# Loading ahead on the sync queue: the attention projection's load/store pair split into separate methods, and the first attention finish restructured

A Trainium2 kernel in raw Bass, reviewed for correctness before it was run.

## The reference

~~~python
import numpy as np
import jax
import jax.numpy as jnp
def _softmax(x, axis=-1):
    return jax.nn.softmax(x, axis=axis)
def _gelu(x):
    return jax.nn.gelu(x, approximate=True)
def _silu(x):
    return jax.nn.silu(x)
def _sigmoid(x):
    return jax.nn.sigmoid(x)
def _layernorm(x, axis=-1, eps=1e-05):
    m = jnp.mean(x, axis=axis, keepdims=True)
    v = jnp.var(x, axis=axis, keepdims=True)
    return (x - m) / jnp.sqrt(v + eps)
def _scatter_add(tgt, idx, src, axis=0):
    return tgt.at[idx].add(src)
def _segment_sum(src, seg, n):
    return jax.ops.segment_sum(src, seg, n)
kernel_name = 'mk_gnn_resnorm_d4_gnn_r8_e509a9'
def setup_inputs(seed: int=0):
    np.random.seed(seed)
    _w = jnp.asarray
    def _rec_inputs():
        import jax
        import jax.numpy as jnp
        _gk = jax.random.key(seed)
        x = -0.0002117 + 1 * jax.random.normal(jax.random.fold_in(_gk, 1), (6250, 256), jnp.float32)
        _s = jax.random.randint(jax.random.fold_in(_gk, 2), (50000,), 0, 6250, jnp.int32)
        _d = jax.random.randint(jax.random.fold_in(_gk, 3), (50000,), 0, 6250, jnp.int32)
        _loop = jnp.arange(6250, dtype=jnp.int32)
        src = jnp.concatenate([_s, _d, _loop])
        dst = jnp.concatenate([_d, _s, _loop])
        _o = jnp.argsort(dst, stable=True)
        src = src[_o]
        dst = dst[_o]
        edge_type_16 = jax.random.randint(jax.random.fold_in(_gk, 13), (106250,), 0, 16, jnp.int32)
        edge_weight1 = jax.random.uniform(jax.random.fold_in(_gk, 14), (106250, 1), jnp.float32, 0.0, 0.999998)
        return (x, src, dst, edge_type_16, edge_weight1)
    x, src, dst, edge_type_16, edge_weight1 = _rec_inputs()
    def _L0_gnn_setup():
        import jax, jax.numpy as jnp
        import numpy as np
        NEG_SLOPE = 0.2
        N_NODES = 12500
        N_EDGES = 200000
        IN_CH = 256
        HEADS = 4
        OUT_CH = 64
        key = jax.random.key(seed)
        k1, k2, k3, k4, k5 = jax.random.split(key, 5)
        x = jax.random.normal(k1, (N_NODES, IN_CH), dtype=jnp.float32)
        edge_index = jax.random.randint(k2, (2, N_EDGES), 0, N_NODES, dtype=jnp.int64)
        W = jax.random.normal(k3, (IN_CH, HEADS * OUT_CH), dtype=jnp.float32) / np.sqrt(IN_CH)
        att_src = jax.random.normal(k4, (HEADS, OUT_CH), dtype=jnp.float32) / np.sqrt(OUT_CH)
        att_dst = jax.random.normal(k5, (HEADS, OUT_CH), dtype=jnp.float32) / np.sqrt(OUT_CH)
        bias = jnp.zeros((HEADS * OUT_CH,), dtype=jnp.float32)
        return {'graph_node_features': x, 'edge_index': edge_index, 'W': W, 'att_src': att_src, 'att_dst': att_dst, 'bias': bias}
    _L0_gnn_all = _L0_gnn_setup()
    _L0_gnn_in = {k: v for k, v in _L0_gnn_all.items() if k in ('W', 'att_src', 'att_dst', 'bias')}
    del _L0_gnn_all
    def _L1_gnn_setup():
        import jax, jax.numpy as jnp
        import numpy as np
        N_NODES = 12500
        N_EDGES = 37500
        DIM = 256
        LN_EPS = 1e-05
        key = jax.random.key(seed)
        ks = jax.random.split(key, 4)
        scale = 1.0 / np.sqrt(DIM)
        h = jax.random.normal(ks[0], (N_NODES, DIM), dtype=jnp.float32)
        edge_index = jax.random.randint(ks[1], (2, N_EDGES), 0, N_NODES, dtype=jnp.int64)
        W1 = jax.random.normal(ks[2], (DIM, DIM), dtype=jnp.float32) * scale
        b1 = jnp.zeros((DIM,), dtype=jnp.float32)
        W2 = jax.random.normal(ks[3], (DIM, DIM), dtype=jnp.float32) * scale
        b2 = jnp.zeros((DIM,), dtype=jnp.float32)
        eps = jnp.zeros((), dtype=jnp.float32)
        gamma = jnp.ones((DIM,), dtype=jnp.float32)
        beta = jnp.zeros((DIM,), dtype=jnp.float32)
        return {'h': h, 'edge_index': edge_index, 'W1': W1, 'b1': b1, 'W2': W2, 'b2': b2, 'eps': eps, 'gamma': gamma, 'beta': beta}
    _L1_gnn_all = _L1_gnn_setup()
    _L1_gnn_in = {k: v for k, v in _L1_gnn_all.items() if k in ('W1', 'b1', 'W2', 'b2', 'eps', 'gamma', 'beta')}
    del _L1_gnn_all
    def _L2_gnn_setup():
        import jax, jax.numpy as jnp
        import numpy as np
        N, E = (6250, 100000)
        H, C_IN, C_HID, C_OUT = (4, 256, 64, 64)
        NEG_SLOPE = 0.2
        def leaky_relu(x, s=NEG_SLOPE):
            return jnp.where(x >= 0, x, s * x)
        def gat_conv(x, src, dst, W, att_src, att_dst, bias, n_nodes):
            Hh, Cc = (att_src.shape[1], att_src.shape[2])
            h = (x @ W).reshape(n_nodes, Hh, Cc)
            a_src = (h * att_src).sum(-1)
            a_dst = (h * att_dst).sum(-1)
            alpha = leaky_relu(a_src[src] + a_dst[dst])
            m = jax.ops.segment_max(alpha, dst, num_segments=n_nodes)
            e = jnp.exp(alpha - m[dst])
            denom = jax.ops.segment_sum(e, dst, num_segments=n_nodes)
            w = e / jnp.clip(denom, 1e-16)[dst]
            out = jax.ops.segment_sum(w[:, :, None] * h[src], dst, num_segments=n_nodes)
            return out.reshape(n_nodes, Hh * Cc) + bias
        key = jax.random.key(seed)
        ks = jax.random.split(key, 10)
        glorot = lambda k, shp: jax.random.normal(k, shp, jnp.float32) * np.sqrt(2.0 / (shp[0] + shp[-1]))
        return {'x': jax.random.normal(ks[0], (N, C_IN), jnp.float32), 'edge_index': jax.random.randint(ks[1], (2, E), 0, N, jnp.int32), 'W1': glorot(ks[2], (C_IN, H * C_HID)), 'att_src1': glorot(ks[3], (1, H, C_HID)), 'att_dst1': glorot(ks[4], (1, H, C_HID)), 'b1': jnp.zeros((H * C_HID,), jnp.float32), 'W2': glorot(ks[5], (H * C_HID, H * C_OUT)), 'att_src2': glorot(ks[6], (1, H, C_OUT)), 'att_dst2': glorot(ks[7], (1, H, C_OUT)), 'b2': jnp.zeros((H * C_OUT,), jnp.float32)}
    _L2_gnn_all = _L2_gnn_setup()
    _L2_gnn_in = {k: v for k, v in _L2_gnn_all.items() if k in ('W1', 'att_src1', 'att_dst1', 'b1', 'W2', 'att_src2', 'att_dst2', 'b2')}
    del _L2_gnn_all
    def _L3_gnn_setup():
        import jax, jax.numpy as jnp
        import numpy as np
        N_NODES = 2500
        N_EDGES = 40000
        NUM_RELS = 16
        IN_FEAT = 256
        OUT_FEAT = 256
        key = jax.random.key(seed)
        k_h, k_w, k_n, k_s, k_d, k_r = jax.random.split(key, 6)
        h = jax.random.normal(k_h, (N_NODES, IN_FEAT), dtype=jnp.float32)
        weight = jax.random.normal(k_w, (NUM_RELS, IN_FEAT, OUT_FEAT), dtype=jnp.float32)
        norm = jax.random.uniform(k_n, (N_EDGES, 1), dtype=jnp.float32)
        src = jax.random.randint(k_s, (N_EDGES,), 0, N_NODES, dtype=jnp.int32)
        dst = jax.random.randint(k_d, (N_EDGES,), 0, N_NODES, dtype=jnp.int32)
        rel_type = jax.random.randint(k_r, (N_EDGES,), 0, NUM_RELS, dtype=jnp.int32)
        return {'h': h, 'weight': weight, 'norm': norm, 'src': src, 'dst': dst, 'rel_type': rel_type}
    _L3_gnn_all = _L3_gnn_setup()
    _L3_gnn_in = {k: v for k, v in _L3_gnn_all.items() if k in ('weight',)}
    del _L3_gnn_all
    return {'x': x, 'src': src, 'dst': dst, 'edge_type_16': edge_type_16, 'edge_weight1': edge_weight1, 'L0_gnn_W': _L0_gnn_in['W'], 'L0_gnn_att_src': _L0_gnn_in['att_src'], 'L0_gnn_att_dst': _L0_gnn_in['att_dst'], 'L0_gnn_bias': _L0_gnn_in['bias'], 'L1_gnn_W1': _L1_gnn_in['W1'], 'L1_gnn_b1': _L1_gnn_in['b1'], 'L1_gnn_W2': _L1_gnn_in['W2'], 'L1_gnn_b2': _L1_gnn_in['b2'], 'L1_gnn_eps': _L1_gnn_in['eps'], 'L1_gnn_gamma': _L1_gnn_in['gamma'], 'L1_gnn_beta': _L1_gnn_in['beta'], 'L2_gnn_W1': _L2_gnn_in['W1'], 'L2_gnn_att_src1': _L2_gnn_in['att_src1'], 'L2_gnn_att_dst1': _L2_gnn_in['att_dst1'], 'L2_gnn_b1': _L2_gnn_in['b1'], 'L2_gnn_W2': _L2_gnn_in['W2'], 'L2_gnn_att_src2': _L2_gnn_in['att_src2'], 'L2_gnn_att_dst2': _L2_gnn_in['att_dst2'], 'L2_gnn_b2': _L2_gnn_in['b2'], 'L3_gnn_weight': _L3_gnn_in['weight']}
def reference(x, src, dst, edge_type_16, edge_weight1, L0_gnn_W, L0_gnn_att_src, L0_gnn_att_dst, L0_gnn_bias, L1_gnn_W1, L1_gnn_b1, L1_gnn_W2, L1_gnn_b2, L1_gnn_eps, L1_gnn_gamma, L1_gnn_beta, L2_gnn_W1, L2_gnn_att_src1, L2_gnn_att_dst1, L2_gnn_b1, L2_gnn_W2, L2_gnn_att_src2, L2_gnn_att_dst2, L2_gnn_b2, L3_gnn_weight):
    import jax
    import jax.numpy as jnp
    def _L0_gnn_ref(graph_node_features, edge_index, W, att_src, att_dst, bias):
        import jax, jax.numpy as jnp
        import numpy as np
        NEG_SLOPE = 0.2
        N_NODES = 12500
        N_EDGES = 200000
        IN_CH = 256
        HEADS = 4
        OUT_CH = 64
        x = graph_node_features
        N = x.shape[0]
        H, C = att_src.shape
        x_lin = (x @ W).reshape(N, H, C)
        a_src = jnp.einsum('nhc,hc->nh', x_lin, att_src)
        a_dst = jnp.einsum('nhc,hc->nh', x_lin, att_dst)
        loop = jnp.arange(N, dtype=edge_index.dtype)
        src = jnp.concatenate([edge_index[0], loop])
        dst = jnp.concatenate([edge_index[1], loop])
        alpha = jax.nn.leaky_relu(a_src[src] + a_dst[dst], NEG_SLOPE)
        amax = jax.ops.segment_max(alpha, dst, num_segments=N)
        amax = jnp.where(jnp.isfinite(amax), amax, 0.0)
        ex = jnp.exp(alpha - amax[dst])
        denom = jax.ops.segment_sum(ex, dst, num_segments=N)
        alpha_n = ex / (denom[dst] + 1e-16)
        msg = x_lin[src] * alpha_n[:, :, None]
        out = jax.ops.segment_sum(msg, dst, num_segments=N)
        return out.reshape(N, H * C) + bias
    def _L1_gnn_ref(h, edge_index, W1, b1, W2, b2, eps, gamma, beta):
        import jax, jax.numpy as jnp
        import numpy as np
        N_NODES = 12500
        N_EDGES = 37500
        DIM = 256
        LN_EPS = 1e-05
        src, dst = (edge_index[0], edge_index[1])
        agg = jax.ops.segment_sum(h[src], dst, num_segments=h.shape[0])
        z = (1.0 + eps) * h + agg
        z = jax.nn.relu(z @ W1 + b1) @ W2 + b2
        r = z + h
        mu = jnp.mean(r, axis=-1, keepdims=True)
        var = jnp.mean(jnp.square(r - mu), axis=-1, keepdims=True)
        ln = (r - mu) * jax.lax.rsqrt(var + LN_EPS) * gamma + beta
        return jax.nn.relu(ln)
    def _L2_gnn_ref(x, edge_index, W1, att_src1, att_dst1, b1, W2, att_src2, att_dst2, b2):
        import jax, jax.numpy as jnp
        import numpy as np
        N, E = (6250, 100000)
        H, C_IN, C_HID, C_OUT = (4, 256, 64, 64)
        NEG_SLOPE = 0.2
        def leaky_relu(x, s=NEG_SLOPE):
            return jnp.where(x >= 0, x, s * x)
        def gat_conv(x, src, dst, W, att_src, att_dst, bias, n_nodes):
            Hh, Cc = (att_src.shape[1], att_src.shape[2])
            h = (x @ W).reshape(n_nodes, Hh, Cc)
            a_src = (h * att_src).sum(-1)
            a_dst = (h * att_dst).sum(-1)
            alpha = leaky_relu(a_src[src] + a_dst[dst])
            m = jax.ops.segment_max(alpha, dst, num_segments=n_nodes)
            e = jnp.exp(alpha - m[dst])
            denom = jax.ops.segment_sum(e, dst, num_segments=n_nodes)
            w = e / jnp.clip(denom, 1e-16)[dst]
            out = jax.ops.segment_sum(w[:, :, None] * h[src], dst, num_segments=n_nodes)
            return out.reshape(n_nodes, Hh * Cc) + bias
        n = x.shape[0]
        loops = jnp.arange(n, dtype=edge_index.dtype)
        src = jnp.concatenate([edge_index[0], loops])
        dst = jnp.concatenate([edge_index[1], loops])
        h1 = gat_conv(x, src, dst, W1, att_src1, att_dst1, b1, n)
        h1 = jax.nn.relu(h1)
        out = gat_conv(h1, src, dst, W2, att_src2, att_dst2, b2, n)
        return out
    def _L3_gnn_ref(h, weight, norm, src, dst, rel_type):
        import jax, jax.numpy as jnp
        import numpy as np
        N_NODES = 2500
        N_EDGES = 40000
        NUM_RELS = 16
        IN_FEAT = 256
        OUT_FEAT = 256
        transformed = jnp.einsum('ni,rio->rno', h, weight)
        msg = transformed[rel_type, src] * norm
        out = jax.ops.segment_sum(msg, dst, num_segments=h.shape[0])
        return out
    edge_index = jnp.stack([src, dst])
    x = _layernorm(x + _L0_gnn_ref(x, edge_index, L0_gnn_W, L0_gnn_att_src, L0_gnn_att_dst, L0_gnn_bias), axis=-1)
    x = _layernorm(x + _L1_gnn_ref(x, edge_index, L1_gnn_W1, L1_gnn_b1, L1_gnn_W2, L1_gnn_b2, L1_gnn_eps, L1_gnn_gamma, L1_gnn_beta), axis=-1)
    x = _layernorm(x + _L2_gnn_ref(x, edge_index, L2_gnn_W1, L2_gnn_att_src1, L2_gnn_att_dst1, L2_gnn_b1, L2_gnn_W2, L2_gnn_att_src2, L2_gnn_att_dst2, L2_gnn_b2), axis=-1)
    x = _layernorm(x + _L3_gnn_ref(x, L3_gnn_weight, edge_weight1, src, dst, edge_type_16), axis=-1)
    return x
_drawn_inputs = setup_inputs
def setup_inputs(seed=0):
    import zlib
    import numpy as np
    out = dict(_drawn_inputs(seed))
    spreads = {'L0_gnn_bias': (0.0, 0.1),
     'L1_gnn_b1': (0.0, 0.702),
     'L1_gnn_b2': (0.0, 0.41),
     'L1_gnn_gamma': (1.0, 0.2),
     'L1_gnn_beta': (0.0, 0.1),
     'L2_gnn_b1': (0.0, 0.1),
     'L2_gnn_b2': (0.0, 0.1)}
    factors = {'L2_gnn_att_dst1': 3.524, 'L2_gnn_att_src2': 4.429, 'L2_gnn_att_dst2': 8.0}
    for name, (base, spread) in spreads.items():
        noise = np.random.default_rng([zlib.crc32(name.encode()), seed]).standard_normal(out[name].shape)
        drawn = base * np.exp(spread * noise) if base else spread * noise
        out[name] = jnp.asarray(drawn.astype(out[name].dtype))
    for name, factor in factors.items():
        out[name] = (out[name] * factor).astype(out[name].dtype)
    return out
~~~

## The kernel before

This version passed the check below.

Parts that the change does not touch are left out, as marked.

~~~python
from contextlib import ExitStack
import concourse.bass as bass
from concourse import mybir
FP32 = mybir.dt.float32
BF16 = mybir.dt.bfloat16
I32 = mybir.dt.int32
U32 = mybir.dt.uint32
ALU = mybir.AluOpType
ACT = mybir.ActivationFunctionType
AX = mybir.AxisListType
ENG = mybir.EngineType
P = 128
NODES, EDGES, DIM = 6250, 106250, 256
HEADS, CH = 4, 64
RELS = 16
BLOCKS = -(-NODES // P)
LAST = NODES - (BLOCKS - 1) * P
PADN = BLOCKS * P
TILES = -(-EDGES // P)
TAIL = EDGES - (TILES - 1) * P
STEPS = TILES + BLOCKS - 1
K = 15
BATCHES = -(-STEPS // K)
STEPP = BATCHES * K
CHUNKS = -(-STEPP // P)
CPAD = CHUNKS * P
SLOTS = 3
RING = 5
HC = CH + 3
ROW = HEADS * HC
GROUP = 7
GROUPS = BLOCKS // GROUP
BIG = 1.0e30
NOWHERE = 1 << 20
LN_EPS = 1e-5
SLOPE = 0.2
SKIP = "block numbers are counts of 48 comparisons, so 0..48"
def flat(ap):
    return ap.rearrange("p a b -> p (a b)")
class Memory(ExitStack):
# ... lines 41 to 43 left out
    def sb(self, name, shape, dtype):
        return self.enter_context(self.nc.sbuf_tensor(f"sb_{name}", shape, dtype))
    def ps(self, name, shape):
        return self.enter_context(self.nc.psum_tensor(f"ps_{name}", shape, FP32))
# ... lines 48 to 59 left out
def lay_out_walk(nc, sem, g, src, dst, etype, weight):
    W = 3 * P + 1
    tab = nc.dram_tensor("edge_table", [TILES + 1, W], I32).ap()
    wtab = nc.dram_tensor("weight_table", [TILES + 1, P], FP32).ap()
    full = (TILES - 1) * P
    with Memory(nc) as sb:
# ... lines 66 to 101 left out
        NARR = 7
        with nc.Block() as block:
            @block.gpsimd
            def _(pool):
# ... lines 106 to 109 left out
                pool.iota(thr[:, :], [[0, 1]], base=P, channel_multiplier=P,
                          allow_small_or_imprecise_dtypes=True).then_inc(const, 1)
                pool.iota(pid[:, :], [[0, 1]], base=0, channel_multiplier=1,
                          allow_small_or_imprecise_dtypes=True).then_inc(const, 1)
                pool.iota(sidx[:, :], [[1, CPAD + 1]], base=-1, channel_multiplier=0,
                          allow_small_or_imprecise_dtypes=True).then_inc(const, 1)
                pool.iota(sid[:, :], [[P, CHUNKS]], base=0, channel_multiplier=1,
                          allow_small_or_imprecise_dtypes=True).then_inc(const, 1)
                pool.iota(g.iota_f[:, :], [[1, P]], base=0, channel_multiplier=0,
                          allow_small_or_imprecise_dtypes=True).then_inc(const, 1)
                pool.iota(g.iota_p[:, :], [[0, 1]], base=0, channel_multiplier=1,
                          allow_small_or_imprecise_dtypes=True).then_inc(const, 1)
                pool.memset(g.ones[:, :], 1.0).then_inc(const, 1)
                pool.memset(g.ident[:, :], 0.0).then_inc(const, 1)
# ... lines 124 to 137 left out
            def _(sp):
# ... lines 139 to 170 left out
                for h in range(HEADS):
                    sp.dma_start(g.marks[:, h, :].rearrange("(c p) e -> p c e", p=P), mrow[:, :, :])\
                        .then_inc(stored, 16)
                sp.dma_start(g.places.rearrange("(c p) e -> p c e", p=P), dlb[:, :, :])\
                    .then_inc(stored, 16)
                sp.wait_ge(stored, 16 * (HEADS + 1))
            @block.tensor
            def _(pe):
# ... lines 179 to 199 left out
                for a in range(NARR):
                    for c in range(CHUNKS):
                        if n >= 2:
                            pe.wait_ge(saved, n - 1)
                        nc.tensor.transpose(p_tr[:, n % 2, 0:P], arr[:, a, c, :], g.ident[:, :])\
                            .then_inc(turned, 1)
                        n += 1
            @block.scalar
            def _(act):
                n = 0
                for a in range(NARR):
                    out = (g.rows, g.rel_rows, g.place, g.edge_w, g.follows, g.starts, g.ends)[a]
                    for c in range(CHUNKS):
                        z = min((c + 1) * P, STEPP)
                        n += 1
                        act.wait_ge(turned, n)
                        act.activation(out[:, c * P:z], p_tr[:, (n - 1) % 2, 0:z - c * P],
                                       ACT.Copy).then_inc(saved, 1)
# ... lines 218 to 277 left out
        with nc.Block() as block:
# ... lines 279 to 302 left out
            def _(pe):
                for c in range(CHUNKS):
# ... lines 305 to 307 left out
                    for i in range(2):
                        last = nc.tensor.matmul(p_first[:, i * P:(i + 1) * P], ones[:, :],
                                                diags[:, i, :], start=True, stop=True)
                    last.then_inc(gt, 1)
def load_nodes(nc, sem, g, x):
# ... lines 313 to 325 left out
FROM = 1
def free_at(c, k):
    return c * GROUP + (max(k - 1, 0) + FROM)
def through(c, k):
    return c * GROUP + (k + 1 + FROM)
class Projection:
    PARTS = ((0, GROUP // 2 + 1), (GROUP // 2 + 1, GROUP))
    H66 = CH + 2
    def __init__(self, nc, sem, sb, g, tag, y, W, att_src, att_dst, y_done=None, p_t=None):
# ... lines 335 to 340 left out
        self.yT = sb.sb(f"{tag}_yt", [P, 2, DIM], FP32)
        self.y_in = sb.sb(f"{tag}_y_in", [P, GROUP, DIM], FP32)
        self.rows = sb.sb(f"{tag}_rows", [P, GROUP, ROW], FP32)
        self.v = sb.sb(f"{tag}_v", [P, BLOCKS, 2 * HEADS], FP32)
        self.rest = sb.sb(f"{tag}_rest", [P, BLOCKS, 2 * HEADS], FP32)
        self.p_t = sb.ps(f"{tag}_pt", [P, 2, 512]) if p_t is None else p_t
        self.p_y = sb.ps(f"{tag}_py", [P, 2, 512])
        self.loaded, self.ready, self.own = sem(f"{tag}_loaded"), sem(f"{tag}_ready"), sem(f"{tag}_own")
        self.turned, self.copied = sem(f"{tag}_turned"), sem(f"{tag}_copied")
        self.mult, self.evac, self.put = sem(f"{tag}_mult"), sem(f"{tag}_evac"), sem(f"{tag}_put")
        self.rows_free = sem(f"{tag}_rows_free")
        self.y_ok = [sem(f"{tag}_y_ok{i}") for i in range(2)]
    def relay(self, pool):
        for s in (self.turned, self.copied, self.mult, self.evac, self.rows_free):
            pool.sem_inc(s, FROM)
        with pool.Fori(0, GROUPS) as c:
            pool.wait_ge(self.put, c * 16 + 16)
            pool.sem_inc(self.rows_free, 1)
    def load_weights(self, sp):
        sp.dma_start(self.w_sb[:, :, :], self.W.rearrange("(k p) n -> p k n", p=P))\
            .then_inc(self.loaded, 16)
        for i, a in enumerate((self.att_src, self.att_dst)):
            sp.dma_start(self.att[:, i, :], a.partition_broadcast(P)).then_inc(self.loaded, 16)
    def load_and_store(self, sp, c):
        if self.y_done is not None:
            sp.wait_ge(self.y_done, c + 1)
        for i, (a, z) in enumerate(self.PARTS):
            sp.wait_ge(self.turned, c * GROUP + FROM)
            sp.dma_start(self.y_in[:, a:z, :], self.y[:, bass.ds(c * GROUP + a, z - a), 0:DIM])\
                .then_inc(self.y_ok[i], 16)
        sp.wait_ge(self.evac, through(c, GROUP - 1))
        sp.dma_start(self.g.table[bass.ds(c * (GROUP * P), GROUP * P), :]
                     .rearrange("(b p) r -> p b r", p=P), self.rows[:, :, :])\
            .then_inc(self.put, 16)
    def tensor(self, pe, c):
        nc, p_t, p_y, yT = self.nc, self.p_t, self.p_y, self.yT
        for k in range(GROUP + 1):
            if k < GROUP:
                for i, (a, z) in enumerate(self.PARTS):
                    if k == a:
                        pe.wait_ge(self.y_ok[i], c * 16 + 16)
                pe.wait_ge(self.copied, free_at(c, k))
                for i in range(2):
                    last = nc.tensor.transpose(p_t[:, k % 2, i * P:(i + 1) * P],
                                               self.y_in[:, k, i * P:(i + 1) * P],
                                               self.g.ident[:, :])
                last.then_inc(self.turned, 1)
            if k:
                pe.wait_ge(self.copied, through(c, k - 1))
# ... lines 390 to 395 left out
    def scalar(self, act, c):
        for k in range(GROUP + 1):
            if k < GROUP:
                act.wait_ge(self.turned, through(c, k))
                act.wait_ge(self.mult, free_at(c, k))
                act.activation(self.yT[:, k % 2, :], self.p_t[:, k % 2, 0:DIM], ACT.Copy)\
                    .then_inc(self.copied, 1)
            if k:
                if k == 1:
                    act.wait_ge(self.rows_free, c + FROM)
                act.wait_ge(self.mult, through(c, k - 1))
                y = self.p_y[:, (k - 1) % 2, 0:HEADS * self.H66]\
# ... lines 408 to 433 left out
    def split(self, dve):
        w = Own(self.own, self.prepared)
        v, rest, sc = self.v, self.rest, self.g.scores
        dve.wait_ge(self.evac, BLOCKS + FROM)
        w.step(dve, dve.tensor_copy(sc[:, :, 0, :], v[:, :, :]))
        w.step(dve, dve.tensor_tensor(rest[:, :, :], v[:, :, :], sc[:, :, 0, :], ALU.subtract))
        w.step(dve, dve.tensor_copy(sc[:, :, 1, :], rest[:, :, :]))
        w.step(dve, dve.tensor_tensor(rest[:, :, :], rest[:, :, :], sc[:, :, 1, :], ALU.subtract))
        w.step(dve, dve.tensor_copy(sc[:, :, 2, :], rest[:, :, :]))
def project(nc, sem, g, tag, y, W, att_src, att_dst):
    with Memory(nc) as sb:
        pr = Projection(nc, sem, sb, g, tag, y, W, att_src, att_dst)
        with nc.Block() as block:
            @block.gpsimd
            def _(pool):
                pr.relay(pool)
            @block.sync
            def _(sp):
                pr.load_weights(sp)
                with sp.Fori(0, GROUPS) as c:
                    pr.load_and_store(sp, c)
                sp.wait_ge(pr.put, 16 * GROUPS)
            @block.tensor
            def _(pe):
                pe.wait_ge(pr.ready, 1)
                with pe.Fori(0, GROUPS) as c:
                    pr.tensor(pe, c)
            @block.scalar
            def _(act):
                act.wait_ge(pr.ready, 1)
                with act.Fori(0, GROUPS) as c:
                    pr.scalar(act, c)
            @block.vector
            def _(dve):
                pr.prepare(dve)
                pr.split(dve)
def aggregate_attention(nc, sem, g, tag, first=False):
    OHS = RING
    KH = K * HEADS
    HK = K + 1
    CIN, TOP = 2 * KH, 2 * KH + HEADS
    with Memory(nc) as sb:
        G = sb.sb(f"{tag}_rows", [P, SLOTS, K, ROW], FP32)
# ... lines 477 to 483 left out
        D = sb.sb(f"{tag}_node_scores", [P, K, 2 * HEADS], FP32)
# ... lines 485 to 494 left out
        A = sb.sb(f"{tag}_alpha", [P, TOP + KH], FP32)
# ... lines 496 to 516 left out
        FREE = SLOTS * K
        NCH, PRE = 22, 25
        AHEAD = OHS - 1
        LOOPS = (BATCHES - 1) // SLOTS
        PEELED = BATCHES - LOOPS * SLOTS
# ... lines 522 to 542 left out
        with nc.Block() as block:
# ... lines 544 to 564 left out
            def _(sp):
                def load(q, i, b):
                    if first:
                        sp.wait_ge(t01_ok, q + 1)
# ... lines 569 to 586 left out
            def _(pe):
# ... lines 588 to 610 left out
                def sum_up(q, b, k):
# ... lines 612 to 616 left out
                    nc.tensor.matmul(p_sum[:, k % OHS, 0:ROW], onehot[:, k % OHS, :], G[:, b, k, :],
                                     start=True, stop=True).then_inc(summed, 1)
                def maxima(q):
                    node_scores(q)
                    turn_scores(q)
                    turn_tops(q)
                def turn(q, i, b, last=False):
                    for k in range(K):
                        sum_up(q, b, k)
                        if k in PRODUCTS and not last:
                            PRODUCTS[k](q + 1)
                PRODUCTS = {2: node_scores, 4: turn_scores, 6: turn_tops}
# ... lines 629 to 648 left out
            def _(dve):
# ... lines 650 to 679 left out
                def head(k, n, j, m, w):
# ... lines 681 to 687 left out
                    if k == 1:
# ... lines 689 to 693 left out
                        dve.tensor_tensor(by_k(sm[:, 0:KH]), slot(m)[:, :, :, 0], d[:, :, 0:HEADS],
                                          ALU.max).then_inc(sm_ok, 1)
                    if k == 2:
                        dve.wait_ge(pseg_ok, n + 1)
# ... lines 698 to 774 left out
                def maxima(at, n, j, m, w):
                    if at in HEADS_AT:
                        head(HEADS_AT[at], n, j, m, w)
                    if at in TAILS_AT:
                        tail(TAILS_AT[at], n, m, w)
                def turn(q, i, b, last=False):
                    w = Own(own, q * NCH + PRE)
                    blk = blocks_of(q, ENG.DVE)
# ... lines 783 to 794 left out
                HEADS_AT = {0: 0, 5: 1, 7: 2, 8: 3}
                TAILS_AT = {9: 0, 11: 1, 12: 2, 13: 3, 14: 4, 15: 5, 16: 6, 24: 7}
# ... lines 797 to 815 left out
def aggregate(nc, sem, g, tag, table, rows, weights):
    OHS = RING
    with Memory(nc) as sb:
        G = sb.sb(f"{tag}_rows", [P, SLOTS, K, DIM], FP32)
# ... lines 820 to 827 left out
        FREE = SLOTS * K
        AHEAD = OHS - 1
        LOOPS = (BATCHES - 1) // SLOTS
        PEELED = BATCHES - LOOPS * SLOTS
# ... lines 832 to 837 left out
        with nc.Block() as block:
# ... lines 839 to 856 left out
            def _(pe):
                def turn(q, i, b):
                    pe.wait_ge(rows_in[b], i * (16 * K) + 16 * K)
                    for k in range(K):
                        pe.wait_ge(onehot_ok, q * K + k + 1)
                        pe.wait_ge(added, q * K + k + 1)
                        nc.tensor.matmul(p_sum[:, k % OHS, 0:DIM], onehot[:, k % OHS, :],
                                         G[:, b, k, :], start=True, stop=True).then_inc(summed, 1)
                all_batches(pe, turn)
            @block.vector
            def _(dve):
                def make_onehot(q, k):
# ... lines 869 to 874 left out
                    else:
                        dve.tensor_scalar(onehot[:, k % OHS, :], g.iota_f[:, :],
                                          g.place[:, bass.ds(s, 1)], weights[:, bass.ds(s, 1)],
                                          ALU.is_equal, ALU.mult).then_inc(onehot_ok, 1)
                def turn(q, i, b, last=False):
                    _, blk = nc.values_load_multi_w_load_instructions(
                        g.block_of[0:1, bass.ds(q * K, K)], engines=[ENG.DVE], min_val=0,
# ... lines 882 to 901 left out
class Norm:
    STEPS = 3 * GROUP + 2
# ... lines 904 to 934 left out
class Transform:
    PAIR = 2
    BANKS = 4
    FULL = RELS // PAIR
    BUF = tuple(k % 2 for k in range(GROUP - 1)) + (2,)
# ... lines 940 to 960 left out
    def load_weights(self, sp):
        for i in range(2):
            sp.dma_start(self.w3[:, i, :, :],
                         self.weight[:, i * P:(i + 1) * P, :].rearrange("r p d -> p r d"))\
                .then_inc(self.loaded, 16)
    def load(self, sp, c):
        if not isinstance(c, int):
            sp.wait_ge(self.turned, c * GROUP)
        sp.wait_ge(self.x_done, c + 1)
        sp.dma_start(self.x_in[:, :, :], self.g.X[:, bass.ds(c * GROUP, GROUP), :])\
            .then_inc(self.x_ok, 16)
    def store(self, sp, j):
        y = self.g.by_rel.rearrange("(r n) d -> n r d", n=PADN)
        for half in range(2):
# ... lines 975 to 977 left out
    def turn_over(self, pe, c, k):
        if k == 0:
            pe.wait_ge(self.x_ok, c * 16 + 16)
        for i in range(2):
            last = self.nc.tensor.transpose(self.p_t[:, i * P:(i + 1) * P],
                                            self.x_in[:, k, i * P:(i + 1) * P], self.g.ident[:, :])
        last.then_inc(self.turned, 1)
    def tensor(self, pe, c, last_group=False):
        for k in range(GROUP):
            j = c * GROUP + k
# ... lines 988 to 1000 left out
                last.then_inc(self.mult, 1)
    def copy_turned(self, act, c, k):
        act.wait_ge(self.turned, c * GROUP + k + 1)
        act.activation(self.xT[:, self.BUF[k], :], self.p_t[:, 0:DIM], ACT.Copy)\
            .then_inc(self.copied, 1)
    def scalar(self, act, c, k, last=False):
        j = c * GROUP + k
        if k + 1 < GROUP:
            self.copy_turned(act, c, k + 1)
        elif not last:
            self.copy_turned(act, c + 1, 0)
        for n in range(self.FULL):
            if n % (self.FULL // 2) == 0:
                act.wait_ge(self.out_free[n // (self.FULL // 2)], j + FROM)
            act.wait_ge(self.mult, j * self.FULL + n + 1)
            act.activation(self.out[:, n * self.PAIR:(n + 1) * self.PAIR, :]
                           .rearrange("p r d -> p (r d)"), self.p_y[:, n % self.BANKS, :], ACT.Copy)\
                .then_inc(self.read, 1)
def finish_attention(nc, sem, g, tag, bias, guard, norm, store, then=None, rel=None):
    with Memory(nc) as sb:
        own_rows = sb.sb(f"{tag}_own_rows", [P, GROUP, ROW], FP32)
        T = sb.sb(f"{tag}_t", [P, GROUP, DIM], FP32)
        bias_sb = sb.sb(f"{tag}_bias", [P, DIM], FP32)
        den = sb.sb(f"{tag}_den", [P, GROUP * HEADS], FP32)
        lone = sb.sb(f"{tag}_lone", [P, GROUP * HEADS], FP32)
        self_w = sb.sb(f"{tag}_self_w", [P, GROUP * HEADS], FP32)
        bias_in, rows_in, rows_used = sem(f"{tag}_bias_in"), sem(f"{tag}_rows_in"), sem(f"{tag}_used")
        own, done, stored = sem(f"{tag}_own"), sem(f"{tag}_done"), sem(f"{tag}_stored")
        ln = Norm(nc, sem, sb, tag, 1) if norm else None
        NV = 9 + (Norm.STEPS + 1 if norm else 0)
        pr = Projection(nc, sem, sb, g, then[0], g.sums, *then[1:], y_done=done) if then else None
        tr = Transform(nc, sem, sb, g, rel, done) if rel is not None else None
        with nc.Block() as block:
            @block.gpsimd
            def _(pool):
                pool.sem_inc(rows_used, FROM)
                if then:
                    pr.relay(pool)
                if tr:
                    tr.relay(pool)
            @block.sync
            def _(sp):
                if then:
                    pr.load_weights(sp)
                sp.dma_start(bias_sb[:, :], bias.partition_broadcast(P)).then_inc(bias_in, 16)
                def load(c):
                    sp.wait_ge(rows_used, c + FROM)
                    sp.dma_start(own_rows[:, :, :],
                                 g.table[bass.ds(c * (GROUP * P), GROUP * P), :]
                                 .rearrange("(b p) r -> p b r", p=P)).then_inc(rows_in, 16)
                if then:
                    load(0)
                    with sp.Fori(0, GROUPS - 1) as c:
                        load(c + 1)
                        pr.load_and_store(sp, c)
                    pr.load_and_store(sp, GROUPS - 1)
                    sp.wait_ge(pr.put, 16 * GROUPS)
                    return
                if tr:
                    load(0)
                    tr.load_weights(sp)
                    tr.load(sp, 0)
                    with sp.Fori(0, GROUPS - 1) as c:
                        load(c + 1)
                        for k in range(GROUP):
                            if k == GROUP - 2:
                                tr.load(sp, c + 1)
                            tr.store(sp, c * GROUP + k)
                    for k in range(GROUP):
                        tr.store(sp, (GROUPS - 1) * GROUP + k)
                    for half in range(2):
                        sp.wait_ge(tr.put[half], 16 * BLOCKS)
                    return
                with sp.Fori(0, GROUPS) as c:
                    load(c)
                    if store:
                        sp.wait_ge(done, c + 1)
                        sp.dma_start(g.nodes[bass.ds(c * (GROUP * P), GROUP * P), :]
                                     .rearrange("(b p) d -> p b d", p=P),
                                     g.X[:, bass.ds(c * GROUP, GROUP), :]).then_inc(stored, 16)
                if store:
                    sp.wait_ge(stored, 16 * GROUPS)
            if then:
                @block.tensor
                def _(pe):
                    pe.wait_ge(pr.ready, 1)
                    with pe.Fori(0, GROUPS) as c:
                        pr.tensor(pe, c)
                @block.scalar
                def _(act):
                    act.wait_ge(pr.ready, 1)
                    with act.Fori(0, GROUPS) as c:
                        pr.scalar(act, c)
            if tr:
                @block.tensor
                def _(pe):
                    pe.wait_ge(tr.loaded, 32)
                    tr.turn_over(pe, 0, 0)
                    with pe.Fori(0, GROUPS - 1) as c:
                        tr.tensor(pe, c)
                    tr.tensor(pe, GROUPS - 1, last_group=True)
                @block.scalar
                def _(act):
                    ln.scalar(act, 0, 0)
                    tr.copy_turned(act, 0, 0)
                    with act.Fori(0, GROUPS - 1) as c:
                        for k in range(GROUP):
                            tr.scalar(act, c, k)
                            if k == 1:
                                ln.scalar(act, c + 1, 0)
                    for k in range(GROUP):
                        tr.scalar(act, GROUPS - 1, k, last=k == GROUP - 1)
            elif norm:
                @block.scalar
                def _(act):
                    with act.Fori(0, GROUPS) as c:
                        ln.scalar(act, c, 0)
            @block.vector
            def _(dve):
                if then:
                    pr.prepare(dve)
                dve.wait_ge(bias_in, 16)
                with dve.Fori(0, GROUPS) as c:
                    w = Own(own, c * NV)
                    blocks = bass.ds(c * GROUP, GROUP)
# ... lines 1126 to 1133 left out
                    w.step(dve, dve.tensor_tensor(den[:, :], den[:, :], lone[:, :], ALU.add))
                    w.step(dve, dve.tensor_scalar(den[:, :], den[:, :], 1e-16, None, guard))
                    w.step(dve, dve.reciprocal(den[:, :], den[:, :]))
                    dve.wait_ge(rows_in, c * 16 + 16)
                    dve.tensor_tensor(t, r[:, :, 1:CH + 1], wide(self_w), ALU.mult)\
                        .then_inc(rows_used, 1)
                    dve.wait_ge(rows_used, c + 1 + FROM)
                    w.step(dve, dve.tensor_tensor(t, t, s[:, :, 1:CH + 1], ALU.add))
                    w.step(dve, dve.tensor_tensor(t, t, wide(den), ALU.mult))
                    w.step(dve, dve.tensor_tensor(
                        T[:, :, :], T[:, :, :],
                        bias_sb[:, :].unsqueeze(1).to_broadcast([P, GROUP, DIM]), ALU.add))
                    if not norm:
                        dve.tensor_scalar(g.sums[:, blocks, 0:DIM], T[:, :, :], 0.0, None, ALU.max)\
                            .then_inc(done, 1)
                    else:
                        x = g.X[:, blocks, :]
                        w.step(dve, dve.tensor_tensor(x, x, T[:, :, :], ALU.add))
                        ln.vector(dve, w, c, 0,
                                  lambda k: flat(g.X[:, bass.ds(c * GROUP + k, 1), :]))
                        dve.sem_inc(done, 1)
                    assert w.n == NV, w.n
                if then:
                    pr.split(dve)
def perceptron(nc, sem, g, W1, b1, W2, b2, eps, gamma, beta, then):
    with Memory(nc) as sb:
# ... lines 1160 to 1164 left out
        Z = sb.sb("mlp_z", [P, GROUP, DIM], FP32)
        mlp_out = sb.sb("mlp_out", [P, GROUP, DIM], FP32)
        R = sb.sb("mlp_r", [P, GROUP, DIM], FP32)
# ... lines 1168 to 1172 left out
        loaded, own = sem("mlp_loaded"), sem("mlp_own")
        z_ok, turned, copied = sem("mlp_z_ok"), sem("mlp_turned"), sem("mlp_copied")
        hid, hid_ok, mult, evac = sem("mlp_hid"), sem("mlp_hid_ok"), sem("mlp_mult"), sem("mlp_evac")
        ln = Norm(nc, sem, sb, "mlp_norm", 2)
        out_free = sem("mlp_out_free")
        NV = 1 + 2 + 1 + 2 * Norm.STEPS
        done = sem("mlp_done")
        pr = Projection(nc, sem, sb, g, then[0], g.X, *then[1:], y_done=done, p_t=p_t)
        with nc.Block() as block:
            @block.gpsimd
            def _(pool):
                for s in (turned, copied, hid, hid_ok, mult, evac):
                    pool.sem_inc(s, FROM)
                pool.sem_inc(out_free, 1)
                pr.relay(pool)
            @block.sync
            def _(sp):
                sp.dma_start(w1[:, :, :], W1.rearrange("(k p) n -> p k n", p=P)).then_inc(loaded, 16)
                sp.dma_start(w2[:, :, :], W2.rearrange("(k p) n -> p k n", p=P)).then_inc(loaded, 16)
                for i in range(2):
                    sp.dma_start(b1c[:, i:i + 1], b1[i * P:(i + 1) * P].rearrange("(p a) -> p a", a=1))\
                        .then_inc(loaded, 16)
                for i, a in enumerate((b2, gamma, beta)):
                    sp.dma_start(vec[:, i, :], a.partition_broadcast(P)).then_inc(loaded, 16)
                sp.dma_start(one_eps[:, :], eps.partition_broadcast(P)).then_inc(loaded, 16)
                pr.load_weights(sp)
                with sp.Fori(0, GROUPS) as c:
                    pr.load_and_store(sp, c)
                sp.wait_ge(pr.put, 16 * GROUPS)
            @block.tensor
            def _(pe):
                def layers(c):
                    pe.wait_ge(z_ok, c + 1)
                    for k in range(GROUP + 2):
                        if k < GROUP:
                            pe.wait_ge(copied, free_at(c, k))
                            for i in range(2):
                                last = nc.tensor.transpose(p_t[:, k % 2, i * P:(i + 1) * P],
                                                           Z[:, k, i * P:(i + 1) * P], g.ident[:, :])
                            last.then_inc(turned, 1)
                        if 1 <= k <= GROUP:
                            j = k - 1
                            pe.wait_ge(copied, through(c, j))
                            pe.wait_ge(hid_ok, free_at(c, j))
                            for o in range(2):
                                for i in range(2):
# ... lines 1219 to 1235 left out
                layers(1)
                with pe.Fori(0, GROUPS - 2) as c:
                    layers(c + 2)
                    pr.tensor(pe, c)
# ... lines 1240 to 1242 left out
            def _(act):
                def layers(c, roots=None):
                    for k in range(GROUP + 2):
                        if k < GROUP:
                            act.wait_ge(turned, through(c, k))
                            act.wait_ge(hid, free_at(c, k))
                            act.activation(zT[:, k % 2, :], p_t[:, k % 2, 0:DIM], ACT.Copy)\
                                .then_inc(copied, 1)
                        if 1 <= k <= GROUP:
# ... lines 1252 to 1254 left out
                            for o in range(2):
                                last = act.activation(hT[:, j % 2, o * P:(o + 1) * P],
                                                      p_h[:, j % 2, o * P:(o + 1) * P], ACT.Relu,
                                                      bias=b1c[:, o:o + 1])
                            last.then_inc(hid_ok, 1)
                        if k >= 2:
# ... lines 1261 to 1279 left out
            def _(dve):
# ... lines 1281 to 1286 left out
                def make_z(c):
                    blocks = bass.ds(c * GROUP, GROUP)
                    dve.scalar_tensor_tensor(out=Z[:, :, :], in0=g.X[:, blocks, :],
                                             scalar=one_eps[:, 0:1],
                                             in1=g.sums[:, blocks, 0:DIM], op0=ALU.mult,
                                             op1=ALU.add).then_inc(z_ok, 1)
                def group(c, last=False):
                    w = Own(own, c * NV + 1)
                    blocks = bass.ds(c * GROUP, GROUP)
# ... lines 1296 to 1316 left out
def last_norm(nc, sem, g, out):
    with Memory(nc) as sb:
        own, done, stored = sem("end_own"), sem("end_done"), sem("end_stored")
        ln = Norm(nc, sem, sb, "end", 1)
        NV = 1 + Norm.STEPS
        with nc.Block() as block:
            @block.sync
            def _(sp):
                with sp.Fori(0, GROUPS - 1) as c:
                    sp.wait_ge(done, c + 1)
                    sp.dma_start(out[bass.ds(c * (GROUP * P), GROUP * P), :]
                                 .rearrange("(b p) d -> p b d", p=P),
                                 g.X[:, bass.ds(c * GROUP, GROUP), :]).then_inc(stored, 16)
                sp.wait_ge(done, GROUPS)
                a, z = (GROUPS - 1) * GROUP, BLOCKS - 1
                sp.dma_start(out[a * P:z * P, :].rearrange("(b p) d -> p b d", p=P), g.X[:, a:z, :])\
                    .then_inc(stored, 16)
                sp.dma_start(out[z * P:NODES, :], g.X[0:LAST, z, :]).then_inc(stored, 16)
                sp.wait_ge(stored, 16 * (GROUPS + 1))
            @block.scalar
            def _(act):
                with act.Fori(0, GROUPS) as c:
                    ln.scalar(act, c, 0)
            @block.vector
            def _(dve):
                with dve.Fori(0, GROUPS) as c:
                    w = Own(own, c * NV)
                    x = g.X[:, bass.ds(c * GROUP, GROUP), :]
                    w.step(dve, dve.tensor_tensor(x, x, g.sums[:, bass.ds(c * GROUP, GROUP), 0:DIM],
                                                  ALU.add))
                    ln.vector(dve, w, c, 0, lambda k: flat(g.X[:, bass.ds(c * GROUP + k, 1), :]))
                    dve.sem_inc(done, 1)
                    assert w.n == NV, w.n
class Kept:
    def __init__(self, nc, sb, attention):
# ... lines 1352 to 1370 left out
        self.table = nc.dram_tensor("gat_rows", [PADN, ROW], FP32).ap()
        self.nodes = nc.dram_tensor("node_rows", [PADN, DIM], FP32).ap()
        self.by_rel = nc.dram_tensor("relation_rows", [RELS * PADN, DIM], FP32).ap()
        self.marks = nc.dram_tensor("segment_marks", [CPAD, HEADS, P + 1], FP32).ap()
        self.places = nc.dram_tensor("places_in_block", [CPAD, P], BF16).ap()
        self.turned01 = nc.dram_tensor("edge_to_node", [BATCHES * P, K, P], BF16).ap()
def graph_layers(nc, a, out, stages=99):
    with Memory(nc) as sb, Memory(nc) as attention:
        used = []
        def sem(name):
            used.append(nc.alloc_semaphore(name))
            return used[-1]
        g = Kept(nc, sb, attention)
        todo = [
            lambda: lay_out_walk(nc, sem, g, a["src"], a["dst"], a["edge_type_16"],
                                 a["edge_weight1"]),
            lambda: load_nodes(nc, sem, g, a["x"]),
            lambda: project(nc, sem, g, "p0", g.X, a["L0_gnn_W"], a["L0_gnn_att_src"]
                            .rearrange("h c -> (h c)"), a["L0_gnn_att_dst"].rearrange("h c -> (h c)")),
            lambda: aggregate_attention(nc, sem, g, "a0", first=True),
            lambda: finish_attention(nc, sem, g, "f0", a["L0_gnn_bias"], ALU.add, True, True),
            lambda: aggregate(nc, sem, g, "a1", g.nodes, g.rows, None),
            lambda: perceptron(nc, sem, g, a["L1_gnn_W1"], a["L1_gnn_b1"], a["L1_gnn_W2"],
                               a["L1_gnn_b2"], a["L1_gnn_eps"], a["L1_gnn_gamma"],
                               a["L1_gnn_beta"],
                               ("p2", a["L2_gnn_W1"],
                                a["L2_gnn_att_src1"].rearrange("a h c -> (a h c)"),
                                a["L2_gnn_att_dst1"].rearrange("a h c -> (a h c)"))),
            lambda: aggregate_attention(nc, sem, g, "a2"),
            lambda: finish_attention(nc, sem, g, "f2", a["L2_gnn_b1"], ALU.max, False, False,
                                     ("p3", a["L2_gnn_W2"],
                                      a["L2_gnn_att_src2"].rearrange("a h c -> (a h c)"),
                                      a["L2_gnn_att_dst2"].rearrange("a h c -> (a h c)"))),
            lambda: aggregate_attention(nc, sem, g, "a3"),
            attention.close,
            lambda: finish_attention(nc, sem, g, "f3", a["L2_gnn_b2"], ALU.max, True, False,
                                     rel=a["L3_gnn_weight"]),
            lambda: aggregate(nc, sem, g, "a4", g.by_rel, g.rel_rows, g.edge_w),
            lambda: last_norm(nc, sem, g, out),
        ]
        for stage in todo[:stages]:
            stage()
            nc.clear_and_free_semaphores(used)
            used.clear()
            nc.all_engine_barrier()
        return g
INPUTS = ["x", "src", "dst", "edge_type_16", "edge_weight1", "L0_gnn_W", "L0_gnn_att_src",
          "L0_gnn_att_dst", "L0_gnn_bias", "L1_gnn_W1", "L1_gnn_b1", "L1_gnn_W2", "L1_gnn_b2",
          "L1_gnn_eps", "L1_gnn_gamma", "L1_gnn_beta", "L2_gnn_W1", "L2_gnn_att_src1",
          "L2_gnn_att_dst1", "L2_gnn_b1", "L2_gnn_W2", "L2_gnn_att_src2", "L2_gnn_att_dst2",
          "L2_gnn_b2", "L3_gnn_weight"]
def kernel(**inputs):
    import numpy as np
    import concourse.bacc as bacc
    from concourse.bass_utils import run_bass_kernel_spmd
    nc = bacc.Bacc("TRN2", target_bir_lowering=False, num_devices=1)
    arrays, args = {}, {}
    for name in INPUTS:
# ... lines 1429 to 1432 left out
        args[name] = nc.dram_tensor(name, v.shape, mybir.dt.from_np(v.dtype),
                                    kind="ExternalInput").ap()
    out = nc.dram_tensor("out", [NODES, DIM], FP32, kind="ExternalOutput").ap()
# ... lines 1436 to 1439 left out
~~~

## The change

The sync engine used to load a group of seven node blocks, wait until that group's result had been evacuated, store it, and only then load the next group. The change splits `load_and_store` into `load` and `store` and adds `load_next`. In the stand-alone projection, each half of `y_in` is now refilled for group c+1 as soon as TensorE has transposed that half of group c. The first attention finish likewise fetches the own rows of group c+1 before it waits to store the nodes of group c. The `store` flag disappears because the only path that read it always stores.

~~~diff
--- before.py
+++ after.py
@@ -360,15 +360,22 @@
         sp.dma_start(self.w_sb[:, :, :], self.W.rearrange("(k p) n -> p k n", p=P))\
             .then_inc(self.loaded, 16)
         for i, a in enumerate((self.att_src, self.att_dst)):
             sp.dma_start(self.att[:, i, :], a.partition_broadcast(P)).then_inc(self.loaded, 16)
-    def load_and_store(self, sp, c):
+    def load_next(self, sp, c):
+        for i, (a, z) in enumerate(self.PARTS):
+            sp.wait_ge(self.turned, c * GROUP + (z + FROM))
+            sp.dma_start(self.y_in[:, a:z, :],
+                         self.y[:, bass.ds(c * GROUP + (GROUP + a), z - a), 0:DIM])\
+                .then_inc(self.y_ok[i], 16)
+    def load(self, sp, c):
         if self.y_done is not None:
             sp.wait_ge(self.y_done, c + 1)
         for i, (a, z) in enumerate(self.PARTS):
             sp.wait_ge(self.turned, c * GROUP + FROM)
             sp.dma_start(self.y_in[:, a:z, :], self.y[:, bass.ds(c * GROUP + a, z - a), 0:DIM])\
                 .then_inc(self.y_ok[i], 16)
+    def store(self, sp, c):
         sp.wait_ge(self.evac, through(c, GROUP - 1))
         sp.dma_start(self.g.table[bass.ds(c * (GROUP * P), GROUP * P), :]
                      .rearrange("(b p) r -> p b r", p=P), self.rows[:, :, :])\
             .then_inc(self.put, 16)
@@ -449,10 +456,13 @@
                 pr.relay(pool)
             @block.sync
             def _(sp):
                 pr.load_weights(sp)
-                with sp.Fori(0, GROUPS) as c:
-                    pr.load_and_store(sp, c)
+                pr.load(sp, 0)
+                with sp.Fori(0, GROUPS - 1) as c:
+                    pr.load_next(sp, c)
+                    pr.store(sp, c)
+                pr.store(sp, GROUPS - 1)
                 sp.wait_ge(pr.put, 16 * GROUPS)
             @block.tensor
             def _(pe):
                 pe.wait_ge(pr.ready, 1)
@@ -1015,9 +1025,9 @@
             act.wait_ge(self.mult, j * self.FULL + n + 1)
             act.activation(self.out[:, n * self.PAIR:(n + 1) * self.PAIR, :]
                            .rearrange("p r d -> p (r d)"), self.p_y[:, n % self.BANKS, :], ACT.Copy)\
                 .then_inc(self.read, 1)
-def finish_attention(nc, sem, g, tag, bias, guard, norm, store, then=None, rel=None):
+def finish_attention(nc, sem, g, tag, bias, guard, norm, then=None, rel=None):
     with Memory(nc) as sb:
         own_rows = sb.sb(f"{tag}_own_rows", [P, GROUP, ROW], FP32)
         T = sb.sb(f"{tag}_t", [P, GROUP, DIM], FP32)
         bias_sb = sb.sb(f"{tag}_bias", [P, DIM], FP32)
@@ -1051,10 +1061,12 @@
                 if then:
                     load(0)
                     with sp.Fori(0, GROUPS - 1) as c:
                         load(c + 1)
-                        pr.load_and_store(sp, c)
-                    pr.load_and_store(sp, GROUPS - 1)
+                        pr.load(sp, c)
+                        pr.store(sp, c)
+                    pr.load(sp, GROUPS - 1)
+                    pr.store(sp, GROUPS - 1)
                     sp.wait_ge(pr.put, 16 * GROUPS)
                     return
                 if tr:
                     load(0)
@@ -1070,17 +1082,19 @@
                         tr.store(sp, (GROUPS - 1) * GROUP + k)
                     for half in range(2):
                         sp.wait_ge(tr.put[half], 16 * BLOCKS)
                     return
-                with sp.Fori(0, GROUPS) as c:
-                    load(c)
-                    if store:
-                        sp.wait_ge(done, c + 1)
-                        sp.dma_start(g.nodes[bass.ds(c * (GROUP * P), GROUP * P), :]
-                                     .rearrange("(b p) d -> p b d", p=P),
-                                     g.X[:, bass.ds(c * GROUP, GROUP), :]).then_inc(stored, 16)
-                if store:
-                    sp.wait_ge(stored, 16 * GROUPS)
+                def keep(c):
+                    sp.wait_ge(done, c + 1)
+                    sp.dma_start(g.nodes[bass.ds(c * (GROUP * P), GROUP * P), :]
+                                 .rearrange("(b p) d -> p b d", p=P),
+                                 g.X[:, bass.ds(c * GROUP, GROUP), :]).then_inc(stored, 16)
+                load(0)
+                with sp.Fori(0, GROUPS - 1) as c:
+                    load(c + 1)
+                    keep(c)
+                keep(GROUPS - 1)
+                sp.wait_ge(stored, 16 * GROUPS)
             if then:
                 @block.tensor
                 def _(pe):
                     pe.wait_ge(pr.ready, 1)
@@ -1196,9 +1210,10 @@
                     sp.dma_start(vec[:, i, :], a.partition_broadcast(P)).then_inc(loaded, 16)
                 sp.dma_start(one_eps[:, :], eps.partition_broadcast(P)).then_inc(loaded, 16)
                 pr.load_weights(sp)
                 with sp.Fori(0, GROUPS) as c:
-                    pr.load_and_store(sp, c)
+                    pr.load(sp, c)
+                    pr.store(sp, c)
                 sp.wait_ge(pr.put, 16 * GROUPS)
             @block.tensor
             def _(pe):
                 def layers(c):
@@ -1387,24 +1402,24 @@
             lambda: load_nodes(nc, sem, g, a["x"]),
             lambda: project(nc, sem, g, "p0", g.X, a["L0_gnn_W"], a["L0_gnn_att_src"]
                             .rearrange("h c -> (h c)"), a["L0_gnn_att_dst"].rearrange("h c -> (h c)")),
             lambda: aggregate_attention(nc, sem, g, "a0", first=True),
-            lambda: finish_attention(nc, sem, g, "f0", a["L0_gnn_bias"], ALU.add, True, True),
+            lambda: finish_attention(nc, sem, g, "f0", a["L0_gnn_bias"], ALU.add, True),
             lambda: aggregate(nc, sem, g, "a1", g.nodes, g.rows, None),
             lambda: perceptron(nc, sem, g, a["L1_gnn_W1"], a["L1_gnn_b1"], a["L1_gnn_W2"],
                                a["L1_gnn_b2"], a["L1_gnn_eps"], a["L1_gnn_gamma"],
                                a["L1_gnn_beta"],
                                ("p2", a["L2_gnn_W1"],
                                 a["L2_gnn_att_src1"].rearrange("a h c -> (a h c)"),
                                 a["L2_gnn_att_dst1"].rearrange("a h c -> (a h c)"))),
             lambda: aggregate_attention(nc, sem, g, "a2"),
-            lambda: finish_attention(nc, sem, g, "f2", a["L2_gnn_b1"], ALU.max, False, False,
+            lambda: finish_attention(nc, sem, g, "f2", a["L2_gnn_b1"], ALU.max, False,
                                      ("p3", a["L2_gnn_W2"],
                                       a["L2_gnn_att_src2"].rearrange("a h c -> (a h c)"),
                                       a["L2_gnn_att_dst2"].rearrange("a h c -> (a h c)"))),
             lambda: aggregate_attention(nc, sem, g, "a3"),
             attention.close,
-            lambda: finish_attention(nc, sem, g, "f3", a["L2_gnn_b2"], ALU.max, True, False,
+            lambda: finish_attention(nc, sem, g, "f3", a["L2_gnn_b2"], ALU.max, True,
                                      rel=a["L3_gnn_weight"]),
             lambda: aggregate(nc, sem, g, "a4", g.by_rel, g.rel_rows, g.edge_w),
             lambda: last_norm(nc, sem, g, out),
         ]
~~~

## The check

The check is the build for the chip, then a run in the instruction-level simulator with its race detector on. The run must end, and the outputs must be finite and agree with the reference within bounds. The ways it can end:

A. it passes
B. a data race: two accesses to the same memory (SBUF, PSUM or DRAM) that nothing orders, a PSUM bank conflict among them
C. a semaphore race: a wait that different increments can meet, or an increment or clear that is not ordered with a wait and can change what the wait sees
D. deadlock or hang: instructions wait on each other for ever, whether the build finds the cycle, the simulator stops, or the run times out
E. NaN or inf turns up in an output or on the way
F. wrong values: finite, but they differ from the reference by more than the check allows
G. a read of memory that was never written or still holds another tile's data, or an access out of bounds
H. the build refuses the kernel: no space, an operand or instruction that the hardware rules do not allow, or a check of the builder such as low-precision accumulation
I. the chip stops the program with an error

## The review, before the run

Constants: BLOCKS = 49, GROUP = 7, GROUPS = 7, FROM = 1, PARTS = (0,4), (4,7).

**`y_in` refilled early (highest risk).** SP writes it by DMA and PE transposes read it. After block k of group c, `turned` stands at 7c + k + 1 + FROM, counting the pool's FROM. `load_next` waits for `c * GROUP + (z + FROM)`, which is 7c+5 and 7c+8. Those values mean blocks 0..3 and then 0..6 of group c have been read. The increment sits on the second transpose of each block, so both halves of the block are covered. The DMA on blocks 0..3 may run while PE reads blocks 4..6, and these are disjoint.

**`y_ok` counts.** `load(sp, 0)` plus six `load_next` calls give 7×16 on each semaphore. PE waits for `c * 16 + 16`, at most 112. The load for c+1 starts only after `turned` shows that PE passed its wait for c, so no two DMAs on one `y_ok` are in flight together.

**Pool's initial increment.** `load(sp, 0)` waits for `turned` ≥ 1, so the pool's increment precedes every PE increment. The c = 0 waits for 5 and 8 cannot be met another way.

**Implicit ordering removed.** Formerly group c+1 could not be transposed before SP had seen all of group c evacuated. The group boundary must now stand on its own semaphores.
- `p_t`: PE waits for `copied` ≥ `free_at(c, k)`. At k = 0 and 1 this is 7c+1, so every copy of the earlier groups is finished.
- `yT`: ACT waits for `mult` ≥ `free_at(c, k)`, which at k = 0 and 1 means all products of the earlier groups are finished.
- `p_y`: the `evac` wait is in the omitted lines. `free_at` is built for this boundary, and the last blocks of a group leave no other guard visible. This place deserves the least trust.
- `rows`: ACT waits for `rows_free` ≥ c + FROM at k = 1, and the pool raises it only after `put` reaches 16c. The store of group c-1 is therefore complete before the buffer is rewritten.

**Deadlock in `project`.** SP runs load 0, then next 0, store 0, next 1, store 1, and so on.
- `load_next(0)` needs only transposes of group 0, which need no store.
- ACT stalls in group 1 at k = 1 until store 0 lands, and store 0 precedes `load_next(1)`, whose waits need group 1 to progress.
- The last store waits for `evac` ≥ 50 = 49 + 1, which is reachable. `put` totals 112, matching the final wait and the pool's seven waits.

**Bounds.** The largest start in `load_next` is 5·7 + 11 = 46 with length 3, ending at 49. The last `keep` covers node rows 5376..6271 of 6272.

**First finish (`f0`).** `load(c + 1)` waits for `rows_used` ≥ c + 1 + FROM, which the DVE multiply raises as it finishes with `own_rows` of group c. No later visible DVE step reads that buffer, and the `then` and `rel` paths already load ahead in this way.
- `rows_in`: the next increment cannot start before DVE passed its wait for c.
- `keep(c)` waits for `done` ≥ c + 1. DVE's group c+1 needs rows requested before that wait, so there is no cycle.
- `keep` reads blocks 7c..7c+6 of `g.X` while DVE writes the next seven blocks, which are disjoint.
- `stored`: 6 + 1 stores of 16 meet the wait for 112.
- `load` reads `g.table` and `keep` writes `g.nodes`, so DRAM does not overlap.

**Call sites.** All three `finish_attention` calls drop the flag, and `then` in `f2` moves to the correct position. `f0` alone reaches the `keep` path. The `then` path and the perceptron call `load` then `store` in the old order. Constant indices through `bass.ds` were already used, in `load(0)` and in `load_and_store(sp, GROUPS - 1)`.

**Numerics, shapes, space.** No arithmetic, buffer, bank or semaphore is added. `g.X` is fully loaded in an earlier stage behind a barrier, so early reads find written data.

Chances: A 93%, B 2%, C 1.5%, D 1%, E 0.3%, F 0.7%, G 0.5%, H 0.8%, I 0.2%.

Forecast: A.

## The result

The version passed the check.

## Which parts matter

Each of these was run through the same check:

- the change without its part at lines 1400 to 1406 (from `lambda: finish_attention(nc, sem, g, "f2", a["L2_gnn_b1"], ALU.max, Fa`) of the kernel before: was refused by the build ("AssertionError: ran out of SBUF while allocating tensor sb_rel_out (dt.float32[128, 16, 256]); need 16384B, have 6784B (base=222560, top=229344) /   line 1415, in <lambda>: lambda: finish_attention(nc, sem, g, "f2", a["L2_gnn_b1"], ALU.max, False, False, /   line 1042, in finish_attention: tr = Transform(nc, sem, sb, g, rel, done) if rel is not None else None")

## Why

The changed places hold because each early access waits for a count that is reached only once the last visible user of that memory has finished.

**`y_in`, refilled while its group is in work.** `load_next` waits with `sp.wait_ge(self.turned, c * GROUP + (z + FROM))`, which is 7c+5 for blocks 0..3 and 7c+8 for blocks 4..6. TensorE raises `turned` on the second transpose of each block, so after block k it stands at 7c+k+2. Blocks 3 and 6 give exactly 7c+5 and 7c+8. With `a` written for `z`, the waits would be 7c+1 and 7c+5, and the first refill could run before block 0 was read (not run).

**Counts on `y_ok`.** `pr.load(sp, 0)` and six `load_next` calls give 7 × 16 on each semaphore, and TensorE waits for `c * 16 + 16`. The refill waits for transposes that come after that wait, so two loads never share one semaphore in flight.

**The group boundary.** Before, `project` loaded group c+1 only after `sp.wait_ge(self.evac, through(c, GROUP - 1))`, so groups could not overlap. Now they can. GROUP is odd, so block 6 and the next block 0 use the same half of `p_t`, `yT` and `p_y`. `free_at(c, 0)` is 7c+1, equal to `through(c-1, 6)`, so `copied` guards `p_t` and `mult` guards `yT`. The same counts are already asked for at `k == GROUP` of group c-1, where TensorE waits for `copied` and ScalarE for `mult` at `through(c-1, 6)`. So without `max(k - 1, 0)` the first wait would be one short, but by the printed code those earlier waits would still cover `p_t` and `yT` (not run).

**`rows` and the order on SP.** ScalarE waits for `rows_free` at k = 1, and past its initial count the pool raises it only after `put` shows the previous store complete. On SP, `store(c-1)` comes before `load_next(c)`. In the reverse order, ScalarE would stop in group c after copying block 1, with `copied` at 7c+3. TensorE would then transpose block 3 and stop, waiting for 7c+4, with `turned` at 7c+5. SP's wait for 7c+8 could not be met, and the store that frees `rows` would stand behind it (not run).

**`own_rows` in the first finish.** `load(c + 1)` waits for `rows_used` at c + 1 + FROM, raised by the multiply that reads `own_rows` for group c. The `then` and `rel` paths used this order with the same DVE body in the version that passed before. The last `keep` and the six in the loop give `stored` 112, which is what SP waits for.

**The call sites.** The run without the part at lines 1400 to 1406, which holds the `f2` and `f3` calls, shows that removing `store` and editing the calls belong together. The old `f2` call ends `ALU.max, False, False,` followed by the `"p3"` tuple. Under the new signature the second `False` becomes `then`, and the tuple becomes `rel`. `Transform` is then built, and the build stopped at `sb_rel_out`, which "need 16384B, have 6784B". In the code `attention.close` stands after `f2` and before `f3`, the stage meant to hold `Transform`.

**Not settled.** No other part was left out in a run. The guard on `p_y` between groups lies partly in lines left out, and why so little SBUF was free at `f2` is inferred from the place of `attention.close`. No time was measured, so whether the overlap gains anything is open.

## On a chip

The change lets TensorE and ScalarE cross a group boundary together, and the Trainium skill's page "PSUM — Partial Sum Buffer" says that two engines on one bank and quadrant at once make a run on the chip end in an error rather than stall. The visible `turned` and `copied` waits keep the two apart on `p_t`; for `p_y` the explicit guard is in lines left out, so there the evidence is the simulator's pass and ScalarE's issue order. This rests on that page and the code; no chip run is shown.

## The review in hindsight

The forecast of A was right. The deciding step was the one headed "Implicit ordering removed", which saw that the old `evac` wait had kept groups apart and checked each buffer for a guard of its own, together with the counts 7c+5 and 7c+8 for `load_next`.

One statement goes too far: that for `p_y` "the last blocks of a group leave no other guard visible". An indirect one is visible. In `scalar`, the step that takes block 6 from `p_y` stands before the copy of the next group's block 0 into `yT`. TensorE waits for that copy with `pe.wait_ge(self.copied, through(c, k - 1))` before its product. ScalarE takes its instructions in order, so issue order supports the boundary as well, though whether the race detector would accept that alone is not shown.

The arguments at the call sites got one sentence, correct but without saying what a missed edit would do. Binding the old `f2` arguments to the new parameters would have shown `rel` receiving the `"p3"` tuple, which led to the failure in the run without that part.

## What to carry to other kernels

When a load is moved ahead of a store, ask which buffers the old wait protected without naming them, and find for each one a semaphore that still orders its reuse, with the first and last blocks of a group counted out. Keep the step that frees a buffer ahead, on the same queue, of any wait that needs that buffer free. When a positional parameter is removed, bind every call's arguments again by hand: in the run without those edits, one stale call sent a tuple into the next parameter and began a stage that did not fit in SBUF.
